# A change to a kernel

A Trainium2 kernel in Tile. Each change is traced through the code before it is run; then its result is given, and at the end why.

## The inputs

From the reference program:

~~~python
kernel_name = 'mk_macaron_d2_jaxref_r4_c1d1af'
~~~

The reference program's inputs, by name, type and shape:

~~~text
L0_attn_x: float32 [8, 1024, 256]
L0_attn_Wqkv_w: float32 [768, 256]
L0_attn_Wqkv_b: float32 [768]
L0_attn_out_w: float32 [256, 256]
L0_attn_out_b: float32 [256]
L0_attn_gamma_raw: float32 [16]
L0_ffn_w_gate: float32 [704, 256]
L0_ffn_w_up: float32 [704, 256]
L0_ffn_w_down: float32 [256, 704]
L1_attn_w_q: float32 [256, 256]
L1_attn_w_k: float32 [256, 256]
L1_attn_w_v: float32 [256, 256]
L1_attn_w_o: float32 [256, 256]
L1_attn_gate: float32 [16]
L1_attn_memories: float32 [4, 16, 16, 16]
L1_attn_memory_norms: float32 [4, 16, 16]
L1_ffn_W1: float32 [1024, 256]
L1_ffn_b1: float32 [1024]
L1_ffn_W2: float32 [256, 1024]
L1_ffn_b2: float32 [256]
~~~

## The kernel

This version passes the check below. Parts that the changes do not touch are left out, as marked.

~~~python
from contextlib import ExitStack
from types import SimpleNamespace
import concourse.bass as bass
import concourse.tile as tile
from concourse import mybir
from concourse.masks import make_identity
from concourse._compat import with_exitstack
F32 = mybir.dt.float32
F32R = mybir.dt.float32r
I32 = mybir.dt.int32
AF = mybir.ActivationFunctionType
ALU = mybir.AluOpType
AX = mybir.AxisListType
PSUM = bass.MemoryType.PSUM
P = 128
D = 256
H = 16
HD = 16
HT = 8
G = 4
TG = G * P
# ... lines 22 to 24 left out
FP4_MAGIC = 2.0**22 - 64.0
FP4_LEAST = 1.25 * FP4_MAGIC
# ... lines 27 to 54 left out
):
    nc = tc.nc
    NB, S, _ = x.shape
    NG = NB * S // TG
    GB = S // TG
    CB = S // P
    NI = w_gate.shape[0]
# ... lines 62 to 66 left out
    NHALF = NI // 2
    NW = 2 * NI // P
    x_v = x.rearrange("b s d -> (b s) d").rearrange("(g t p) d -> g p t d", t=G, p=P)
    out_v = out.rearrange("b s d -> (b s) d").rearrange("(g t p) d -> g p t d", t=G, p=P)
    const = ctx.enter_context(tc.tile_pool(name="const", bufs=1))
    xpool = ctx.enter_context(tc.tile_pool(name="xpool", bufs=1))
    xn_pool = ctx.enter_context(tc.tile_pool(name="xn_pool", bufs=1))
    ln_pool = ctx.enter_context(tc.tile_pool(name="ln_pool", bufs=2))
# ... lines 75 to 85 left out
    quarters = [(w_gate, 0), (w_up, 0), (w_gate, NHALF), (w_up, NHALF)]
    def load_rows(eng, n0, n1):
        at, end = n0 * P, n1 * P
        while at < end:
            (w, row), off = quarters[at // NHALF], at % NHALF
            n = min(NHALF - off, end - at)
# ... lines 92 to 105 left out
    X = []
    for g in range(NG):
        xg = xpool.tile([P, G, D], F32, name=f"x_{g}")
        X.append(xg)
# ... lines 110 to 116 left out
    wd_n = raw.tile([P, 2, NI], F32, name="wd_n")
    for g in range(1, NG):
        nc.sync.dma_start(out=X[g], in_=x_v[g])
# ... lines 120 to 147 left out
    ones = const.tile([P, P], F32, name="ones")
    nc.gpsimd.memset(ones, 1.0)
    tri = const.tile([P, P], F32, name="tri")
    nc.gpsimd.affine_select(
        out=tri, in_=ones, pattern=[[1, P]], compare_op=ALU.is_ge, fill=0.0, base=0,
# ... lines 153 to 155 left out
    nc.gpsimd.affine_select(
        out=blk8, in_=ones[:, 0:HT], pattern=[[-HD, HT]], compare_op=ALU.is_ge, fill=0.0, base=0,
# ... lines 158 to 164 left out
    nc.vector.tensor_reduce(
        pm, blk8.rearrange("p (h e) -> p e h", e=2), AX.X, ALU.add
# ... lines 167 to 169 left out
        def pin(ins):
            e = ins.ins.engine
            if e in last:
                tc.add_manual_dep(
                    ins.ins, last[e].name,
                    mybir.DependencyInfo(
                        mybir.DependencyClass.NoSync, mybir.DependencyReason.DATA
                    ),
                    reason="order",
                )
            if not loose:
                last[e] = ins.ins
            return ins
# ... lines 183 to 189 left out
    pin, behind = order_keeper()
    def tile_stats(xt, mv):
        st = ln_pool.tile([P, 6], F32, tag="ln_s1", name="ln_s1")
        pin(nc.vector.bn_stats(out=st, in_=xt))
        pin(nc.vector.bn_aggr(out=mv, in_=st))
    def norm_terms(mv, r, b):
        n = mv.shape[1]
        va = ln_pool.tile([P, n], F32, tag="ln_va", name="ln_va", bufs=1)
        def seed():
            pin(nc.vector.tensor_scalar(va, mv[:, :, 1], LN_EPS, None, ALU.add))
# ... lines 200 to 204 left out
            pin(nc.vector.tensor_scalar(b, mv[:, :, 0], -1.0, None, ALU.mult))
# ... lines 206 to 211 left out
    def statistics(sizes, dues):
        mv = ln_pool.tile([P, NG * G, 2], F32, tag="ln_mv", name="ln_mv")
        lr = ln_pool.tile([P, NG * G], F32, tag="ln_r", name="ln_r")
        lb = ln_pool.tile([P, NG * G], F32, tag="ln_b", name="ln_b")
        def work(g0, size):
            out = []
            for n in range(G * g0, G * (g0 + size)):
                out.append(lambda n=n: tile_stats(X[n // G][:, n % G, :], mv[:, n, :]))
            n = slice(G * g0, G * (g0 + size))
            terms = []
            def term(k):
                if not terms:
                    terms.extend(norm_terms(mv[:, n, :], lr[:, n], lb[:, n]))
# ... lines 225 to 228 left out
        for size in sizes:
            size = min(size, NG - g0)
# ... lines 231 to 238 left out
            begun, g0 = due, g0 + size
        def advance(u):
            for share in plan.get(u, ()):
                share()
        def normalize(dst, g, only=None, pin=lambda ins: ins, apart=False):
            def centred(j):
                n = G * g + j
                pin(
                    nc.scalar.activation(
                        dst[:, j, :], X[g][:, j, :], AF.Identity, bias=lb[:, n : n + 1]
                    )
                )
            def scaled(j):
                n = G * g + j
                pin(
                    nc.scalar.activation(
                        dst[:, j, :], dst[:, j, :], AF.Copy, scale=lr[:, n : n + 1]
                    )
                )
            tiles = range(G) if only is None else (only,)
            if apart:
                for j in tiles:
                    centred(j)
            for j in tiles:
                if not apart:
                    centred(j)
                scaled(j)
        return SimpleNamespace(
            mv=mv, lr=lr, first=first, advance=advance, normalize=normalize
        )
# ... lines 269 to 275 stand in the diff
            (GB + 3, 3, 4, NG), [max(0, G * (g - GB) - 4) for g in range(NG)]
        ),
    }
    begun = {}
    def begin(kind, left):
        if kind not in begun:
            ln = statistics(*PLANS[kind])
            begun[kind] = [ln, list(ln.first)]
        ln, shares = begun[kind]
        for _ in range(-(-len(shares) // left)):
            shares.pop(0)()
        if left == 1:
            xn = xn_pool.tile([P, G, D], F32, tag="xn", name="xn")
            ln.normalize(xn, 0)
            begun[kind] = (ln, xn)
    def fp4_scale(v, pool, mul, pin):
        vb = v.rearrange("p (b k) -> p b k", k=16)
        np_, nb, _ = vb.shape
        am = pool.tile([P, nb], F32, tag="q_am", name="q_am")[:np_]
        pin(nc.vector.tensor_reduce(am, vb, AX.X, ALU.max, apply_absolute_value=True))
        sc = pool.tile([P, nb], F32, tag="q_sc", name="q_sc")[:np_]
        pin(nc.vector.tensor_scalar(sc, am, -1.0 / 6.0, -1e-12, ALU.mult, ALU.min))
        rs = pool.tile([P, nb], F32, tag="q_rs", name="q_rs")[:np_]
        pin(nc.vector.tensor_scalar(rs, sc, -FP4_TIE, None, ALU.mult))
        pin(nc.vector.reciprocal(rs, rs))
        pin(mul.tensor_tensor(vb, vb, rs[:, :, None].to_broadcast([np_, nb, 16]), ALU.mult))
        return sc
    def fp4_round(v, sc, pool, mul, pin):
        vb = v.rearrange("p (b k) -> p b k", k=16)
        np_, nb, _ = vb.shape
        mg = pool.tile([P, nb * 16], F32, tag="q_mg", name="q_mg")[:np_]
        nc.scalar.activation(mg, v, AF.Abs, scale=FP4_MAGIC)
        pin(nc.vector.scalar_tensor_tensor(v, mg, FP4_LEAST, v, ALU.max, ALU.add))
        pin(nc.vector.scalar_tensor_tensor(v, mg, FP4_LEAST, v, ALU.max, ALU.subtract))
        pin(mul.tensor_tensor(vb, vb, sc[:, :, None].to_broadcast([np_, nb, 16]), ALU.mult))
    def transpose_group(src, dst, psum, tag, both_act=False, pin=lambda ins: ins):
        for k in range(2):
            pt = psum.tile([P, TG], F32, tag=tag, name="pt")
            for j in range(G):
                pin(
                    nc.tensor.transpose(
                        pt[:, j * P : (j + 1) * P], src[:, j, k * P : (k + 1) * P], ident
                    )
                )
            if k == 0 or both_act:
                nc.scalar.copy(dst[:, k, :], pt)
            else:
                pin(nc.vector.tensor_copy(dst[:, k, :], pt))
    def fp4_first(xn, mg, pool):
        v = xn.rearrange("p t d -> p (t d)")
        vb = v.rearrange("p (b k) -> p b k", k=16)
        nb = G * D // 16
        wide = [P, nb, 16]
        am = pool.tile([P, nb], F32, tag="q0_am", name="q_am")
        pin(nc.vector.tensor_reduce(am, vb, AX.X, ALU.max, apply_absolute_value=True))
        sc = pool.tile([P, nb], F32, tag="q0_sc", name="q_sc")
        pin(nc.vector.tensor_scalar(sc, am, -1.0 / 6.0, -1e-12, ALU.mult, ALU.min))
        rs = pool.tile([P, nb], F32, tag="q0_rs", name="q_rs")
# ... lines 334 to 345 stand in the diff
    with (
        tc.tile_pool(name="prep_ps", bufs=2, space=PSUM, side="right") as prep_ps,
        tc.tile_pool(name="prep_pq", bufs=1, space=PSUM, side="right") as prep_pq,
        tc.tile_pool(name="prep_q", bufs=2, side="right") as prep_q,
    ):
        qp0 = prep_pq.tile([P, 2, 512], F32, name="qp0")
        mg0 = prep_pq.tile([P, 1024], F32, name="mg0")
        mg1 = prep_pq.tile([P, 1024], F32, name="mg1")
        A0.dec = w_a0.tile([P, 4, 4, P], F32, name="dec")
        A0.gq = w_a0.tile([P, 2, P], F32, name="gq")
        A0.gk = w_a0.tile([P, H], F32, name="gk")
        A0.gs = w_a0.tile([P, 2], F32, name="gs")
        ea = prep_q.tile([P, H + 2], F32, name="ea", bufs=1)
        def log_decays():
            pin(nc.scalar.activation(gsig, gsig, AF.Sigmoid))
            pin(nc.scalar.activation(ea, A0.lng, AF.Abs))
            pin(nc.scalar.activation(ea, ea, AF.Exp, scale=-1.0))
            pin(nc.scalar.activation(ea, ea, AF.Ln, bias=1.0))
        ii = prep_q.tile([P, P], I32, name="ii", bufs=1)
        df = prep_q.tile([P, P], F32, name="df", bufs=1)
        nc.gpsimd.iota(ii, pattern=[[1, P]], base=0, channel_multiplier=-1)
        nc.gpsimd.tensor_copy(df, ii)
        nc.gpsimd.tensor_scalar(df, df, 0.0, 1.0, ALU.max, ALU.mult)
        ii2 = prep_q.tile([P, P], I32, name="ii2", bufs=1)
        tf = prep_q.tile([P, P], F32, name="tf", bufs=1)
        nc.gpsimd.iota(ii2, pattern=[[1, P]], base=1, channel_multiplier=0)
        nc.gpsimd.tensor_copy(tf, ii2)
        ii3 = prep_q.tile([P, 1], I32, name="ii3", bufs=1)
        sf = prep_q.tile([P, 1], F32, name="sf", bufs=1)
        nc.gpsimd.iota(ii3, pattern=[[0, 1]], base=P - 1, channel_multiplier=-1)
        nc.gpsimd.tensor_copy(sf, ii3)
        def factors():
            pin(nc.vector.scalar_tensor_tensor(A0.lng, A0.lng, 0.0, ea, ALU.min, ALU.subtract))
            pin(nc.scalar.activation(A0.gk, A0.lng[:, 0:H], AF.Exp, scale=sf))
            pin(nc.scalar.activation(A0.gs, A0.lng[:, H : H + 2], AF.Exp, scale=float(P)))
            for m in range(2):
                pin(
                    nc.scalar.activation(
                        A0.gq[:, m, :], tf, AF.Exp, scale=A0.lng[:, H + m : H + m + 1]
                    )
                )
        def decays(heads):
            for h in heads:
                pin(
                    nc.scalar.activation(
                        A0.dec[:, h % HT // 2, h // HT * 2 + h % 2, :], df, AF.Exp,
                        scale=A0.lng[:, h : h + 1],
                    )
                )
        def scale_part(v, bank, at, cuts):
# ... lines 396 to 399 left out
            pin(nc.vector.tensor_reduce(am, vb, AX.X, ALU.max, apply_absolute_value=True))
# ... lines 401 to 404 left out
            sc = prep_q.tile([P, nb], F32, tag="q_sc", name="q_sc", bufs=3)
            pin(nc.scalar.copy(sc, sp))
            out = []
            for b0, b1 in zip(cuts, cuts[1:]):
# ... lines 409 to 414 left out
                def magnitude(mg, part=part):
                    nm = 16 * (part.stop - part.start)
                    pin(
                        nc.scalar.activation(
                            mg[:, :nm], v[:, 16 * part.start : 16 * part.stop], AF.Abs,
                            scale=FP4_MAGIC,
                        )
                    )
                def round_part(mg, part=part, wide=wide):
                    vp = v[:, 16 * part.start : 16 * part.stop]
                    mg = mg[:, : 16 * wide[1]]
                    for op in (ALU.add, ALU.subtract):
                        pin(nc.vector.scalar_tensor_tensor(vp, mg, FP4_LEAST, vp, ALU.max, op))
                    pin(
                        nc.gpsimd.tensor_tensor(
                            vb[:, part], vb[:, part], sc[:, part, None].to_broadcast(wide),
# ... lines 431 to 433 left out
                out.append((magnitude, round_part))
# ... lines 435 to 437 left out
        def weights_turn(n0, n1):
            pts = []
            for k in range(2):
# ... lines 441 to 448 left out
                pts.append(pt)
# ... lines 450 to 453 left out
        ln = statistics(*PLANS["start"])
# ... lines 455 to 459 left out
        for share in ln.first:
            share()
        xn = xn_pool.tile([P, G, D], F32, tag="xn", name="xn")
        ln.normalize(xn, 0, pin=pin, apart=True)
        round_a(mg0)
        copied_a = weights_turn(0, 3)
        round_b(mg1)
        factors()
        decays(range(0, 3))
        ((mag_x, round_x),) = scale_part(
            xn.rearrange("p t d -> p (t d)"), 0, 128, (0, G * D // 16)
        )
        decays(range(3, 8))
        mag_x(mg0)
        copied_a()
        copied_b = weights_turn(3, 6)
        (mag_c, round_c), (mag_d, round_d) = scale_part(rows(6, NW), 1, 128, (0, 48, 80))
        decays(range(8, 12))
        mag_c(mg1)
        copied_b()
        round_x(mg0)
        mag_d(mg0)
        decays(range(12, H))
        for k in range(2):
            pt = prep_ps.tile([P, TG], F32, tag="pt", name="pt")
            for j in range(G):
                pin(
                    nc.tensor.transpose(
                        pt[:, j * P : (j + 1) * P], xn[:, j, k * P : (k + 1) * P], ident
                    )
                )
            pin(nc.scalar.copy(xt_0[:, k, :], pt))
        round_c(mg1)
        copied_c = weights_turn(6, 9)
# ... lines 494 to 499 stand in the diff
        wd_sc[c] = fp4_scale(wd_n[:, c, :], raw, nc.gpsimd, pin)
    def prep_down(c):
        fp4_round(wd_n[:, c, :], wd_sc.pop(c), raw, nc.gpsimd, pin)
    def prep_down_turn(ps, tag):
        for i, (k0, kn) in enumerate(DCH):
            pt = ps.tile([P, D], F32, tag=tag, name="ptd")
            for c in range(2):
                pin(
                    nc.tensor.transpose(
                        pt[:kn, c * P : (c + 1) * P], wd_n[:, c, k0 : k0 + kn], ident
                    )
                )
            pin(nc.scalar.copy(wd[:kn, i, :], pt[:kn, :]))
    def load_a0():
        A0.wqkv = w_a0.tile([P, 2, 3 * D], F32, name="wqkv")
        A0.ow = w_a0.tile([P, 2, D], F32, name="ow")
        A0.bq = w_a0.tile([P, 2], F32, name="bq")
        A0.bk = w_a0.tile([P, 2], F32, name="bk")
        A0.bv = w_a0.tile([P, D], F32, name="bv")
        A0.ob = w_a0.tile([P, D], F32, name="ob")
        nc.sync.dma_start(out=A0.bv, in_=wqkv_b[2 * D : 3 * D].partition_broadcast(P))
        nc.sync.dma_start(out=A0.ob, in_=out_b.partition_broadcast(P))
        A0.bqp = w_a0.tile([P, 2, 2], F32, name="bqp")
        nc.sync.dma_start(out=A0.wqkv, in_=wqkv_t.rearrange("(k p) n -> p k n", p=P))
        nc.sync.dma_start(out=A0.ow, in_=out_w_t.rearrange("(k p) n -> p k n", p=P))
        nc.sync.dma_start(out=A0.bq, in_=wqkv_b[0:D].rearrange("(m p) -> p m", p=P))
        nc.sync.dma_start(out=A0.bk, in_=wqkv_b[D : 2 * D].rearrange("(m p) -> p m", p=P))
    def prep_decay(r):
        for me in range(4):
# ... lines 529 to 535 left out
    def prep_ternary(w, raw_w, prep, ps, tag):
# ... lines 537 to 540 left out
        def sums():
            pin(
                nc.vector.tensor_reduce(
                    ab, raw_w.rearrange("p k n -> p (k n)"), AX.X, ALU.add,
# ... lines 545 to 547 left out
        def total():
            pa = ps.tile([P, 1], F32, tag=tag, name="pa")
            pin(nc.tensor.matmul(pa, lhsT=ones, rhs=ab, start=True, stop=True))
            pin(nc.vector.tensor_scalar(rc, pa, 1.0 / (P * n), 1e-8, ALU.mult, ALU.max))
            pin(nc.vector.reciprocal(rc, rc))
        def rounded(q):
# ... lines 554 to 558 left out
            pin(
                nc.vector.scalar_tensor_tensor(
                    w[:, part, :].rearrange("p k n -> p (k n)"), wf, 0.5, lo,
                    ALU.is_gt, ALU.subtract,
# ... lines 563 to 576 left out
                    memb[:, c, :, e, :], mem_d[:, c], pm[:, e : e + 1], 1.0, ALU.mult, ALU.mult
                )
        nc.gpsimd.memset(nrmb, 0.0)
        nc.gpsimd.memset(dblk, 0.0)
        for c in range(2):
            nc.gpsimd.tensor_copy(dblk[:, c, c * HT : (c + 1) * HT], blk8)
            for m in range(NM):
                nc.gpsimd.tensor_scalar(
                    nrmb[:, c, :, c, m, :], blk8.rearrange("p (r e) -> p r e", e=2),
                    nrm_d[:, c, m : m + 1], 1.0, ALU.mult, ALU.mult,
                )
        nc.vector.tensor_scalar(gneg, gsig, -1.0, 1.0, ALU.mult, ALU.add)
        nc.vector.tensor_copy(
            gsr.rearrange("p r c e -> p c r e"),
            gsig.rearrange("p (c r e) -> p c r e", c=2, e=2),
        )
    def ffn_fp4(prepare, after):
        with ExitStack() as st:
            lnp = st.enter_context(tc.tile_pool(name="f0_ln", bufs=2))
            hp = st.enter_context(tc.tile_pool(name="f0_h", bufs=3))
            ps_t = st.enter_context(tc.tile_pool(name="f0_pt", bufs=2, space=PSUM))
            ps_h = st.enter_context(tc.tile_pool(name="f0_ph", bufs=2, space=PSUM))
            ps_o = st.enter_context(tc.tile_pool(name="f0_po", bufs=1, space=PSUM))
            ps_q = st.enter_context(tc.tile_pool(name="f0_pq", bufs=1, space=PSUM))
            xts, hs, hts = {}, {}, {}
            raw_w_stack, raw_w = ExitStack(), {}
            ln, xts[0] = begun.pop("fp4")
            qp = ps_q.tile([P, 1024], F32, name="qp")
            def norm(g, tiles):
                if 0 in tiles:
# ... lines 607 to 612 stand in the diff
            def scale(v, pool, at):
                vb = v.rearrange("p (b k) -> p b k", k=16)
                _, nb, _ = vb.shape
                am, sp = qp[:, at : at + nb], qp[:, at + nb : at + 2 * nb]
                pin(nc.vector.tensor_reduce(am, vb, AX.X, ALU.max, apply_absolute_value=True))
                pin(nc.vector.tensor_scalar(sp, am, -1.0 / 6.0, -1e-12, ALU.mult, ALU.min))
                rs = pool.tile([P, nb], F32, tag="q_rs", name="q_rs")
                pin(nc.vector.tensor_scalar(rs, sp, -FP4_TIE, None, ALU.mult))
                pin(nc.vector.reciprocal(rs, rs))
                sc = pool.tile([P, nb], F32, tag="q_sc", name="q_sc")
                copies.append(lambda: pin(nc.scalar.copy(sc, sp)))
                pin(
                    nc.gpsimd.tensor_tensor(
                        vb, vb, rs[:, :, None].to_broadcast([P, nb, 16]), ALU.mult
                    )
                )
                return sc
            def magnitudes(v, mg):
                pin(nc.scalar.activation(mg, v, AF.Abs, scale=FP4_MAGIC))
            def round_(v, sc, mg):
                for op in (ALU.add, ALU.subtract):
                    pin(nc.vector.scalar_tensor_tensor(v, mg, FP4_LEAST, v, ALU.max, op))
                vb = v.rearrange("p (b k) -> p b k", k=16)
                pin(
                    nc.gpsimd.tensor_tensor(
                        vb, vb, sc[:, :, None].to_broadcast(list(vb.shape)), ALU.mult
                    )
                )
            def turn_products(xn):
                xt = lnp.tile([P, 2, TG], F32, tag="xt", name="xt")
                pts = []
                for k in range(2):
# ... lines 645 to 651 left out
                    pts.append(pt)
# ... lines 653 to 656 left out
            def products(i, q, of_up, ps):
                g, j = divmod(i, G)
                for k in range(2):
                    pin(
                        nc.tensor.matmul(
                            ps,
                            lhsT=xts[g][:, k, j * P : (j + 1) * P],
                            rhs=wgu[:, k, (2 * q + of_up) * NHALF : (2 * q + of_up + 1) * NHALF],
# ... lines 665 to 668 left out
            def gated(h, q, pg, pu):
                sg = hp.tile([P, NHALF], F32, tag="sg", name="sg")
                pin(nc.scalar.activation(sg, pg, AF.Silu))
                pin(
                    nc.vector.tensor_tensor(
                        h[:, q * NHALF : (q + 1) * NHALF], sg, pu, ALU.mult
                    )
                )
            def turn(i):
                h, _ = hs.pop(i)
                ht = hp.tile([P, len(DCH), P], F32, tag="ht", name="ht", bufs=HT_BUFS)
# ... lines 680 to 689 left out
            def down(i, ps=ps_o, tag="po"):
                g, j = divmod(i, G)
                ht = hts.pop(i)
# ... lines 693 to 701 left out
                        )
                    )
                pin(
                    nc.vector.scalar_tensor_tensor(
                        X[g][:, j, :], po, 0.5, X[g][:, j, :], ALU.mult, ALU.add
                    )
                )
            def prepared(i):
                if i in (1, 3):
                    prep_down_scale(i // 2)
                elif i in (2, 4):
                    prep_down(i // 2 - 1)
                if i == DOWN:
                    raw_stack.close()
                    load_a0()
                if i % G == 3 and i < 5 * G and i > G:
                    prep_decay(i // G - 1)
                for k, i0 in enumerate((7, 27)):
                    w = (w1, w2)[k]
                    if i == i0:
                        pool = raw_w_stack.enter_context(tc.tile_pool(name="raw_w", bufs=1))
                        raw_w[0] = pool.tile(list(w.shape), F32, name="raw_w")
                        nc.sync.dma_start(
                            out=raw_w[0], in_=(w1_t, w2_t)[k].rearrange("(k p) n -> p k n", p=P)
                        )
                        raw_w[1] = prep_ternary(w, raw_w[0], pool, ps_t, "pt")
                    if i0 < i <= i0 + 16 and i % G == i0 % G:
                        raw_w[1][(i - i0) // G - 1]()
                    if i == i0 + 16:
                        raw_w_stack.close()
# ... lines 732 to 740 stand in the diff
                    copied()
                for q in range(2):
                    if i < NT:
                        pg = ps_h.tile([P, NHALF], F32, tag="pg", name="pg", bufs=1)
                        pu = ps_h.tile([P, NHALF], F32, tag="pu", name="pu")
                        products(i, q, 0, pg)
                        if q == 1 and j == 3 and ahead:
                            xts[g + 1], copied = turn_products(xts[g + 1][0])
                        products(i, q, 1, pu)
                        gated(h, q, pg, pu)
# ... lines 751 to 778 stand in the diff
                        )
                    ln.advance(i)
                    if NT - 18 <= i < NT - 2:
                        begin(after, NT - 2 - i)
                if prepare and i == DOWN:
                    prep_down_turn(ps_t, "pt")
                if prepare and i < DOWN + 3:
                    k = 2 * (i - DOWN)
                    for n in range(max(k, 0), min(k + 2, i - 2)):
                        down(n, *((ps_t, "pt") if n % 2 else ()))
                elif 0 <= i - 3 < NT:
                    down(i - 3)
                if prepare:
                    prepared(i)
    def ffn_ternary(last, after=None):
        with ExitStack() as st:
            lnp = st.enter_context(tc.tile_pool(name="f1_ln", bufs=2))
            hp = st.enter_context(tc.tile_pool(name="f1_h", bufs=2))
            tp = st.enter_context(tc.tile_pool(name="f1_t", bufs=4))
            ps_t = st.enter_context(tc.tile_pool(name="f1_pt", bufs=2, space=PSUM))
            ps_h = st.enter_context(tc.tile_pool(name="f1_ph", bufs=4, space=PSUM))
            ps_o = st.enter_context(tc.tile_pool(name="f1_po", bufs=2, space=PSUM))
            xns, xts, hs = {}, {}, {}
            ln, xns[0] = begun.pop("ternary")
            loose.append("ternary")
            def norm(g):
                xn = xn_pool.tile([P, G, D], F32, tag="xn", name="xn")
                for j in range(G):
                    n = G * g + j
                    pin(
                        nc.vector.tensor_scalar(
                            xn[:, j, :], X[g][:, j, :], ln.mv[:, n, 0:1], ln.lr[:, n : n + 1],
                            ALU.subtract, ALU.mult,
# ... lines 812 to 814 left out
            def biased(j, g):
                xj = X[g][:, j, :]
                pin(nc.vector.tensor_tensor(xj, xj, b2h, ALU.add))
            def norm_turn(g):
                xn = xns.pop(g)
                xh = lnp.tile([P, 2, TG], F32R, tag="xh", name="xh")
                xl = lnp.tile([P, 2, TG], F32R, tag="xl", name="xl")
                for k in range(2):
# ... lines 823 to 828 left out
                    pin(
                        nc.vector.tensor_tensor(
                            xl[:, k, :], pt, xh[:, k, :].bitcast(F32), ALU.subtract
                        )
                    )
                xts[g] = (xh, xl)
            def hidden(g, between):
                xh, xl = xts.pop(g)
                hh = hp.tile([P, NF, TG], F32R, tag="hh", name="hh")
                hl = hp.tile([P, NF, TG], F32R, tag="hl", name="hl")
                for f in range(NF):
# ... lines 840 to 852 left out
                    pin(
                        nc.vector.tensor_tensor(
                            hl[:, f, :], hf, hh[:, f, :].bitcast(F32), ALU.subtract
# ... lines 856 to 861 left out
                hs[g] = (hh, hl)
            def down(g):
                hh, hl = hs.pop(g)
                for j in range(G):
# ... lines 866 to 875 left out
                    pin(
                        nc.vector.scalar_tensor_tensor(
                            X[g][:, j, :], po, 0.5, X[g][:, j, :], ALU.mult, ALU.add
                        )
                    )
                    if last and g == NG - 1:
                        nc.sync.dma_start(out=out_v[g][:, j, :], in_=X[g][:, j, :])
                if last and g < NG - 1:
                    nc.sync.dma_start(out=out_v[g], in_=X[g])
            for g in range(NG + 2):
                between = []
                if g < NG:
                    norm_turn(g)
                    if g + 1 < NG:
                        between.append(lambda: norm(g + 1))
                    between.append(lambda: ln.advance(g))
                    if after and g >= NG - 6:
                        between.append(lambda: begin(after, NG - g))
                if 0 <= g - 1 < NG:
# ... lines 895 to 898 left out
                if 0 <= g - 2 < NG:
                    down(g - 2)
            loose.pop()
    def score_products(pin, kt, qz, sc, r):
        rows = slice(32 * r, 32 * r + 32)
        for m in range(2):
            pin(
                nc.tensor.matmul(
                    sc[:, m, :], lhsT=kt[rows, m, :], rhs=qz[rows, m], start=True, stop=True
                )
            )
    def weigh_score(pin, sc, weight, ap):
        at = ap.tile([P, 4, P], F32, tag="at", name="at")
        pin(
            nc.vector.tensor_tensor(
                at, sc.rearrange("p m (e t) -> p (m e) t", e=2), weight, ALU.mult
# ... lines 915 to 917 left out
    def spaced_values(pool):
        out = []
        for n in range(4):
            vz = pool.tile([P, HT, 3, HD], F32, name=f"vz_{n}")
            nc.gpsimd.memset(vz[:, :, 1, :], 0.0)
            out.append(vz)
# ... lines 924 to 937 left out
        after = sp.tile([P, 2, 2, HD], F32, tag="state", name="state")
# ... lines 939 to 989 left out
    def attn_decay(after):
        with ExitStack() as st:
            lnp = st.enter_context(tc.tile_pool(name="a0_ln", bufs=2))
# ... lines 993 to 997 left out
            ps_s = st.enter_context(tc.tile_pool(name="a0_ps", bufs=4, space=PSUM))
            ps_m = st.enter_context(tc.tile_pool(name="a0_pm", bufs=2, space=PSUM))
            xns, proj, state, chunk, ys = {}, {}, {}, {}, {}
            ln, xns[0] = begun.pop("decay")
            vzs = spaced_values(vp)
            later = []
            def norm(g):
                xn = xn_pool.tile([P, G, D], F32, tag="xn", name="xn")
                ln.normalize(xn, g)
                xns[g] = xn
            def norm_turn(g):
                xt = lnp.tile([P, 2, TG], F32, tag="xt", name="xt")
                transpose_group(xns.pop(g), xt, ps_b, "pb", both_act=True, pin=pin)
                qz = lnp.tile([P, 2, 2, TG], F32, tag="qz", name="qz")
                qg = lnp.tile([P, 2, TG], F32, tag="qg", name="qg")
                kt = lnp.tile([P, 2, TG], F32, tag="kt", name="kt")
                proj[g] = (xt, qz, qg, kt)
            def project(g, m, of_q, ps=ps_b, tag="pb"):
# ... lines 1016 to 1019 left out
                if not of_q:
                    nc.scalar.activation(
                        kt[:, m, :], pp, AF.Identity, bias=A0.bk[:, m : m + 1], scale=QK_SCALE
                    )
                    return
                for e in range(2):
                    nc.scalar.activation(
                        qz[:, m, e, :], pp, AF.Identity,
                        bias=A0.bqp[:, e, m : m + 1], scale=pm[:, e : e + 1],
# ... lines 1029 to 1040 left out
                later.append(decayed)
# ... lines 1042 to 1083 left out
            n = NG * G
            for i in range(n + 3):
                if i == 0:
                    norm_turn(0)
                    for m in range(2):
                        for of_q in (True, False):
                            project(0, m, of_q, ps_s, "sc")
# ... lines 1091 to 1094 left out
                if i < n and j == 0:
                    pin(
                        nc.gpsimd.tensor_tensor(
                            X[g], X[g], A0.ob[:, None, :].to_broadcast([P, G, D]), ALU.add
                        )
                    )
                if 0 <= a < n:
# ... lines 1102 to 1105 left out
                    for r in range(4):
                        sc = ps_s.tile([P, 2, 2 * P], F32, tag="sc", name="sc")
                        score_products(pin, kt[:, :, cols], qz[:, :, :, cols], sc, r)
                        scs.append(sc)
                if 0 <= b < n:
                    vz_b, ats, before, qg_b = chunk.pop(b)
# ... lines 1112 to 1118 left out
                    ys[b] = yt
                if 0 <= a < n:
                    ats = [weigh_score(pin, scs[r], A0.dec[:, r], ap) for r in range(4)]
                    before = state.pop(a, None)
                    if kd is not None:
                        pst = ps_m.tile([P, 2, 2, HD], F32, tag="pm", name="pst")
                        state_products(pin, kd, vz, pst)
                        kept = None
                        if before is not None:
                            kept = sp.tile([P, 2, 2, HD], F32, tag="kept", name="kept")
                            pin(
                                nc.vector.tensor_tensor(
                                    kept, before,
                                    A0.gs[:, :, None, None].to_broadcast([P, 2, 2, HD]),
                                    ALU.mult,
                                )
                            )
                        state[i] = state_update(pin, pst, kept, sp)
                    chunk[a] = (vz, ats, before, qg)
                ahead = i < n and g + 1 < NG
                if ahead and j == 0:
                    norm_turn(g + 1)
                if i < n:
                    keys(i)
                    if ahead:
                        project(g + 1, j // 2, j % 2 == 0)
                    if j == 3 and g + 2 < NG:
                        norm(g + 2)
                    ln.advance(i)
                if n - 16 <= i < n - 4:
# ... lines 1149 to 1157 stand in the diff
                    yt = ys.pop(c)
                    po = ps_m.tile([P, D], F32, tag="pm", name="po")
                    whole(
                        pin, po,
                        [(yt[:, m, :], A0.ow[:, m, :]) for m in range(2)],
                    )
                    def added(po=po, xc=X[c // G][:, c % G, :]):
                        pin(nc.vector.tensor_tensor(xc, po, xc, ALU.add))
                    later.insert(0, added)
            settle()
    def attn_memory(after):
        with ExitStack() as st:
            lnp = st.enter_context(tc.tile_pool(name="a1_ln", bufs=2))
            bp = st.enter_context(tc.tile_pool(name="a1_b", bufs=GB + 2))
            cp = st.enter_context(tc.tile_pool(name="a1_c", bufs=2))
            ap = st.enter_context(tc.tile_pool(name="a1_at", bufs=5))
            sp = st.enter_context(tc.tile_pool(name="a1_s", bufs=3))
            vp = st.enter_context(tc.tile_pool(name="a1_v", bufs=1))
            ps_s = st.enter_context(tc.tile_pool(name="a1_ps", bufs=4, space=PSUM))
            ps_n = st.enter_context(tc.tile_pool(name="a1_pn", bufs=1, space=PSUM))
            xns, proj, sums, mix, state, chunk, ys = {}, {}, {}, {}, {}, {}, {}
            ksum, carry = {}, {}
            vzs = spaced_values(vp)
            ln, xns[0] = begun.pop("memory")
            NR = 4 * 2 * NM * 2
            NQ = NR + H
            def bank(n, shape, name):
                return ps_n.tile(shape, F32, tag=f"b{n}", name=name)
            def norm(g):
                xn = xn_pool.tile([P, G, D], F32, tag="xn", name="xn")
                ln.normalize(xn, g)
                xns[g] = xn
            def norm_turn(g, banks, both_act=True):
                xt = bp.tile([P, 2, TG], F32, tag="xt", name="xt")
                xn = xns.pop(g)
# ... lines 1193 to 1207 left out
            def project(g, m, of_q, pp):
# ... lines 1209 to 1213 left out
                ee = lnp.tile([P, TG], F32, tag="ee", name="ee")
                nc.scalar.activation(ee, pp, AF.Relu, scale=-1.0)
                nc.scalar.activation(ee, ee, AF.Exp, scale=-1.0)
# ... lines 1217 to 1226 left out
            def running_sum(g, m):
                sk = proj[g][2]
                kc = lnp.tile([P, TG], F32, tag=f"kc_{m}", name="kc", bufs=1)
                pin(
                    nc.vector.tensor_tensor_scan(
                        kc, ones[:, 0:1].to_broadcast([P, TG]), sk[:, m, :],
# ... lines 1233 to 1236 left out
                if (g + 1) % GB:
                    carry[m] = lnp.tile([P, 1], F32, tag=f"carry_{m}", name="carry")
                    nc.gpsimd.tensor_copy(carry[m], kc[:, TG - 1 : TG])
            def divisors(g, pr):
                xt, sq, sk = proj[g]
                for c in range(2):
                    nrm = nrmb[:, c].rearrange("p r c m e -> p (r c m e)")
                    for n, (w, q) in enumerate(
                        ((nrm[:, 0:32], sq[:, c, :]), (nrm[:, 32:64], sq[:, c, :]),
                         (dblk[:, c, :], ksum.pop((g, c))))
# ... lines 1247 to 1262 left out
            def weigh(b):
                gs_ = [sums.pop(b * GB + n) for n in range(GB)]
# ... lines 1265 to 1268 left out
                def total():
# ... lines 1270 to 1273 left out
                    pin(nc.vector.tensor_scalar(sb, ones[:NR, :], tot, None, ALU.mult))
# ... lines 1275 to 1279 left out
                def exponents():
                    mx = cp.tile([P, 8, 2], F32, tag="mx", name="mx")
                    pin(
                        nc.vector.tensor_reduce(
                            mx, lv.rearrange("p a m e -> p a e m"), AX.X, ALU.max
                        )
                    )
                    pin(
                        nc.vector.tensor_tensor(
                            lv, lv, mx[:, :, None, :].to_broadcast(wide), ALU.subtract
# ... lines 1290 to 1292 left out
                def shares():
                    sm = cp.tile([P, 8, 2], F32, tag="sm", name="sm")
                    pin(
                        nc.vector.tensor_reduce(
                            sm, lv.rearrange("p a m e -> p a e m"), AX.X, ALU.add
# ... lines 1298 to 1315 left out
            def keys(i, at):
# ... lines 1317 to 1342 left out
                for e in range(2):
                    nc.scalar.activation(
                        qz[:, :, e, :], sq[:, :, cols], AF.Copy, scale=pm[:, e : e + 1]
# ... lines 1346 to 1371 left out
            n = NG * G
            clamps = []
            held = {}
            for i in range(n + 5):
# ... lines 1376 to 1378 left out
                if i == 0:
                    waiting, late = [], []
                    for u in range(min(GB + 1, NG)):
                        norm_turn(u, (2, 3), False)
                        while late:
                            running_sum(*late.pop(0))
                        if u < GB and u + 1 < NG:
                            xns[u + 1] = xn_pool.tile([P, G, D], F32, tag="xn", name="xn")
                        for v in range(G if u < GB else 1):
                            pp = ps_s.tile([P, TG], F32, tag="sc", name="pq" if v % 2 else "pk")
                            waiting.append((project(u, v // 2, v % 2 == 1, pp), u, v))
                            if u < GB and u + 1 < NG:
                                nv = G * (u + 1) + v
                                pin(
                                    nc.vector.tensor_scalar(
                                        xns[u + 1][:, v, :], X[u + 1][:, v, :],
                                        ln.mv[:, nv, 0:1], ln.lr[:, nv : nv + 1],
                                        ALU.subtract, ALU.mult,
                                    )
                                )
                            if len(waiting) > 1 or u == GB:
                                elu, *at_ = waiting.pop(0)
                                elu()
                                if at_ == [u, 2]:
                                    late.append((u, 1))
                                elif at_[1] % 2 == 0:
                                    running_sum(at_[0], at_[1] // 2)
                        if u:
                            if waiting and waiting[0][1] == u - 1:
                                waiting.pop(0)[0]()
# ... lines 1409 to 1415 left out
                    if NG == GB:
                        clamps += divisors(NG - 1, bank(0, [P, TG], "pr"))
                    while clamps:
                        clamps.pop(0)()
# ... lines 1420 to 1427 left out
                def scored(r):
                    if 0 <= a < n:
                        scs[r] = ps_s.tile([P, 2, 2 * P], F32, tag="sc", name="sc")
# ... lines 1431 to 1472 left out
                divide = j == 3 and t < NG
                if divide:
                    clamps += divisors(t, bank(3, [P, TG], "pr"))
                if 0 <= a < n:
# ... lines 1477 to 1483 left out
                    before = state.pop(a, None)
                    if kd is not None:
                        grown = sp.tile([P, 2, 2, HD], F32, tag="state", name="state")
                        for e_ in range(2):
                            nc.scalar.activation(
                                grown[:, :, e_, :], pst[:, :, e_, :], AF.Copy,
                                scale=pm[:, e_ : e_ + 1],
# ... lines 1491 to 1499 left out
                if "sum" in held:
                    running_sum(*held.pop("sum"))
                if i < n:
                    ln.advance(i)
# ... lines 1504 to 1518 left out
                if 0 <= d < n:
                    y = ys.pop(d).rearrange("p (m h) i -> p m (h i)", m=2)
                    for m in range(2):
                        pin(nc.tensor.transpose(pyt[:, m, :], y[:, m, :], ident))
                if 0 <= c < n:
                    nt, mo_c, rw_c = chunk.pop(c)
# ... lines 1525 to 1545 left out
                if clamps:
                    clamps.pop(0)()
# ... lines 1548 to 1551 left out
                if i < n and last < NG:
# ... lines 1553 to 1558 left out
                def output():
                    yt = ys.pop(e)
                    po = bank(1, [P, D], "po")
                    whole(pin, po, [(yt[:, m, :], wo[:, m, :]) for m in range(2)])
                    xe = X[e // G][:, e % G, :]
# ... lines 1564 to 1572 left out
                if i < n and j == 2 and t + 1 < NG:
# ... lines 1574 to 1580 left out
                if i < n and j == 1 and t + 1 < NG:
# ... lines 1582 to 1585 left out
    attn_decay("fp4")
# ... lines 1587 to 1636 left out
~~~

## The check

Each version is built for the chip and then run in the instruction-level simulator with its race detector on. The run must end, and the outputs must be finite and agree with the reference within bounds. A version can fail by a data race, a semaphore race, a deadlock, NaN or inf, wrong values, a read of memory that it has not written, or a refusal by the build. The simulator fills memory that was never written with NaN and refuses most reads of bytes that still belong to an earlier tile. Tile gives a tile its slot at its first write; tiles of one tag take their slots in the order in which the code first writes them, while other ready work may be reordered; a deadlock over slots is found when the kernel is built. The race detector takes semaphore waits and drains, with what follows from them, as order. Queue order serves between TensorE's matmuls and transposes, except in the row-tile case below; on another engine it does not order a compute instruction's write after an earlier compute instruction's read, whatever the distance. It also counts as data races, when nothing orders them, two engines on one PSUM bank and 32-partition quadrant, reads included; two matmuls from different row tiles of one tiling mode into one bank and quadrant; and two Pool instructions in which different Q7 cores both read or both write the same 16 partitions, the cores being counted from each operand's start partition. A wait on an engine's compute instruction covers its earlier compute instructions. Most reads of SBUF or PSUM bytes last written under another tensor's name are refused, padding included.

## Change 1, to the kernel above

~~~diff
--- before.py
+++ after.py
@@ -269,7 +269,7 @@
     NT = NG * G
     PLANS = {
         "start": ((2, 1, 1, 4, 4, 4), [max(0, G * (g - 1)) for g in range(NG)]),
-        "fp4": ((2, 4, 4, 4, 2), [max(0, G * (g - 1)) for g in range(NG)]),
+        "fp4": ((2, 1, 1, 4, 4, 4), [max(0, G * (g - 1)) for g in range(NG)]),
         "decay": ((2, 2, 4, 4, 4), [max(0, G * g - 5) for g in range(NG)]),
         "ternary": ((2, 2, 4, 4, 4), [max(0, g - 1) for g in range(NG)]),
         "memory": (
@@ -334,12 +334,13 @@
         pin(nc.vector.tensor_scalar(rs, sc, -FP4_TIE, None, ALU.mult))
         pin(nc.vector.reciprocal(rs, rs))
         nc.gpsimd.tensor_tensor(vb, vb, rs[:, :, None].to_broadcast(wide), ALU.mult)
-        nc.scalar.activation(mg, v, AF.Abs, scale=FP4_MAGIC)
+        def magnitudes():
+            nc.scalar.activation(mg, v, AF.Abs, scale=FP4_MAGIC)
         def round_it():
             for op in (ALU.add, ALU.subtract):
                 pin(nc.vector.scalar_tensor_tensor(v, mg, FP4_LEAST, v, ALU.max, op))
             nc.gpsimd.tensor_tensor(vb, vb, sc[:, :, None].to_broadcast(wide), ALU.mult)
-        return round_it
+        return magnitudes, round_it
     wgu = w_f0.tile([P, 2, 2 * NI], F32, name="wgu")
     xt_0 = raw.tile([P, 2, TG], F32, name="xt_0")
     wd = w_f0.tile([P, len(DCH), D], F32, name="wd")
@@ -494,6 +495,7 @@
         round_d(mg0)
         copied_c()
         weights_turn(9, NW)()
+        pin(nc.scalar.activation(ea[:, 0:1], ones[:, 0:1], AF.Silu))
         begun["fp4"] = (ln, xt_0)
     wd_sc = {}
     def prep_down_scale(c):
@@ -607,6 +609,7 @@
                     xts[g] = xn_pool.tile([P, G, D], F32, tag="xn", name="xn")
                 for n in tiles:
                     ln.normalize(xts[g], g, n, pin)
+            halves = []
             copies = []
             DOWN = 5
             HT_BUFS = DOWN if prepare else 3
@@ -732,9 +735,22 @@
                 if i == 44:
                     with behind():
                         prep_memory()
+            xn1 = lnp.tile([P, G, D], F32, tag="xn1", name="xn1", bufs=1)
+            for j in range(G):
+                n = G + j
+                pin(
+                    nc.vector.tensor_scalar(
+                        xn1[:, j, :], X[1][:, j, :], ln.mv[:, n, 0:1], ln.lr[:, n : n + 1],
+                        ALU.subtract, ALU.mult,
+                    )
+                )
+            v1 = xn1.rearrange("p t d -> p (t d)")
+            sc1 = fp4_scale(v1, lnp, nc.gpsimd, pin)
+            xts[1] = (xn1,)
             for i in range(NT + 3):
                 g, j = divmod(i, G)
                 ahead = g + 1 < NG
+                quantize = ahead and g > 0
                 h = hp.tile([P, NI], F32, tag="h", name="h") if i < NT else None
                 if i == 0 and not prepare:
                     xts[0], copied = turn_products(xts[0])
@@ -751,28 +767,42 @@
                     if q == 0:
                         if copies:
                             copies.pop(0)()
-                        if i < NT and j == 1 and ahead:
+                        if i < NT and j == 1 and quantize:
                             norm(g + 1, (2,))
                     elif i < NT and j == 3 and ahead:
                         copied()
-                    if 0 < i <= NT and q == (1 if j == 3 else 0):
+                    if 0 < i < NT and q == (1 if j == 3 else 0):
                         magnitudes(hs[i - 1][0], qp[:, 0:NI])
-                if i < NT and ahead and j < 2:
+                    if i == NT - 1:
+                        half = h[:, q * NHALF : (q + 1) * NHALF]
+                        halves.append((half, scale(half, hp, NI + q * NHALF // 8)))
+                    if i == NT:
+                        if q == 1:
+                            copies.pop(0)()
+                        half, sc = halves.pop(0)
+                        mg = qp[:, q * NHALF : (q + 1) * NHALF]
+                        magnitudes(half, mg)
+                        round_(half, sc, mg)
+                if i == 0:
+                    mg = lnp.tile([P, G * D], F32, tag="q_mg", name="q_mg", bufs=1)
+                    magnitudes(v1, mg)
+                    round_(v1, sc1, mg)
+                if i < NT and quantize and j < 2:
                     norm(g + 1, ((0, 1), (3,))[j])
-                if i < NT and j == 2 and ahead:
+                if i < NT and j == 2 and quantize:
                     copies.pop(0)()
                     xn, sc = xts[g + 1]
                     v = xn.rearrange("p t d -> p (t d)")
                     mg = lnp.tile([P, G * D], F32, tag="q_mg", name="q_mg", bufs=1)
                     magnitudes(v, mg)
                     round_(v, sc, mg)
-                if 0 < i <= NT:
+                if 0 < i < NT:
                     round_(*hs[i - 1], qp[:, 0:NI])
                 if 0 <= i - 2 < NT:
                     turn(i - 2)
                 if i < NT:
-                    hs[i] = (h, scale(h, hp, NI))
-                    if j == 1 and ahead:
+                    hs[i] = (h, scale(h, hp, NI) if i < NT - 1 else None)
+                    if j == 1 and quantize:
                         xn = xts[g + 1]
                         xts[g + 1] = (
                             xn, scale(xn.rearrange("p t d -> p (t d)"), lnp, NI + 88)
@@ -1149,9 +1179,11 @@
                     begin(after, n - 4 - i)
                 if i == n - 3:
                     mg = lnp.tile([P, 2, TG], F32, tag="kt", name="mg")
-                    round_it = fp4_first(
+                    magnitudes, round_it = fp4_first(
                         begun["fp4"][1], mg.rearrange("p k n -> p (k n)"), cp
                     )
+                if i == n - 2:
+                    magnitudes()
                 if i == n - 1:
                     round_it()
                 if 0 <= c < n:
~~~

### Trace

1. The diff, hunk by hunk.
- H1: `PLANS["fp4"]` sizes become (2, 1, 1, 4, 4, 4); touches the schedule of `ln_mv`, `ln_r`, `ln_b` writes.
- H2: `fp4_first` defers its `Abs` into `magnitudes()`; touches `mg`, `v`.
- H3: one `Silu` writes `ea[:, 0:1]` from `ones[:, 0:1]`.
- H4: new list `halves`.
- H5: new SBUF tile `xn1` ([P, 4, 256] fp32, `bufs=1`), `fp4_scale` in `lnp` (tags `q_am`, `q_sc`, `q_rs`), `xts[1] = (xn1,)`, flag `quantize`.
- H6: group 1 is rounded at i = 0 (tag `q_mg`); g = 0 skips `norm`; the last tile is quantized in two halves through PSUM `qp`; the `copies` queue is fed differently.
- H7: `magnitudes()` is called at i = n - 2 in `attn_decay`.

2. H1. The new sizes equal those of "start", with the same dues, and sum to 16, as did (2, 4, 4, 4, 2). `size = min(size, NG - g0)` clips them. The first batch stays at 2 groups. Smaller later batches are due at `G * (g - 1)`, and `norm(g + 1, ...)` first runs at i = 4g, which is the due of g + 1. The dues are unchanged, so the deadlines line up as for "start".

3. H5, who writes `ln.mv[:, n]` and `ln.lr[:, n]` for n = 4..7 before the loop? The first size is 2, covering n = 0..7. For "start", `for share in ln.first: share()` runs; for "fp4", `begin` pops all shares by `left == 1`. Lines 231 to 238, which fill `first`, are left out. `begin` normalizes group 0 straight after `first`, so `first` holds the opening batch, and that batch spans two groups by its printed size. The instruction has two fp32 pointer scalars, one dtype, as the Trainium skill, "DVE: scalar operands, raw-bit mode, write accounting and state across instructions", requires. It computes (x - mean) * r, matching `centred` and `scaled` with `b` = -mean. `X[1]` is final: the previous phase ends in `settle()`.

4. H5, tags. `fp4_scale` gives nb = 1024 / 16 = 64 and all-SBUF operands, so the GpSimd multiply is legal and starts at partition 0 on every operand. `sc1` takes one of two `q_sc` slots in `lnp` and is last read at i = 0. The next `lnp` `q_sc` is made at i = 5, so no slot cycle forms. `xts[1][0]` at i = 3, q = 1 is `xn1`, rounded at i = 0. `q_mg` at i = 0 has the same shape and `bufs=1` as at i = 6. Growth is 4096 B for `xn1` plus 512 B for `q_am`; pool totals cannot be formed, since lines 75 to 85 are left out.

5. H6, the `copies` queue; line 751 is context (`if q == 0`) and loops over `for q`.
- i = 0: q = 0 finds it empty; the end appends h0.
- i = 1: pops h0; appends h1; no xn scale, as `quantize` is false.
- i = 2: pops h1; the j == 2 pop is skipped; appends h2.
- i = 5: pops h4; appends h5, x. i = 6: pops h5, then x, then rounds `xts[2]`.
- Last group: `ahead` is false, so there are no x entries.
- i = NT - 1: q = 0 pops h(NT-2), appends half 0; q = 1 appends half 1; the end appends nothing.
- i = NT: q = 0 pops half 0, then rounds it; q = 1 pops half 1, then rounds it.
Every pop has an entry and each `sc` is written before its `round_`. For g = 1, `norm(2, (0, 1))` at i = 4, `(2,)` and `(3,)` at i = 5 cover all four tiles.

6. H6, columns of `qp`. The constant `NI + 88` is 2 * nb for h, so nb = 44, NI = 704, NHALF = 352, which agrees with NW = 11 and cuts (0, 48, 80) over rows 6..11. `q * NHALF // 8` is 0 or 44. Half 0 has nb = 22: `am` 704..725, `sp` 726..747. Half 1: `am` 748..769, `sp` 770..791. Both are under 792 and under 1024. Since 352 = 22 * 16, the 16-blocks are those of the whole h, and the values are the same.

7. Does half 0 overwrite the pending scale of h(NT-2)? That `sp` lies at 748..791, and its copy is popped at i = NT - 1, q = 0, before either half is scaled. Half 1 writes 748..791 later in program order; Tile tracks the write after ScalarE's read. Half 0's `sp` at 726..747 is untouched by half 1. Magnitudes write only 0..703. No scale is lost.

8. Last trips of `mg`. NT - 1 has j = 3, so at q = 1 `magnitudes(hs[NT-2][0], qp[:, 0:NI])` runs, and `round_(*hs[i - 1], ...)` follows since `0 < i < NT`. At i = NT the halves write 0..351 and 352..703 after that read. `hs[NT-1] = (h, None)`; `turn(NT-1)` at i = NT + 1 discards the second item and reads the rounded h. `scale` at q follows `gated(h, q, ...)`, which writes that half.

9. Bank collisions. The Trainium skill, "PSUM — Partial Sum Buffer", states that two engines on one bank and quadrant collide even on disjoint columns. ScalarE writing 352..703 spans both banks of `qp` while VectorE reads 0..351 in bank 0. All are accesses to one tile, `qp`, outside any critical section, and Tile serializes same-bank pairs of two engines within a tensor. Each `scalar_tensor_tensor` takes one PSUM input, `mg`. GpSimd touches `rs`, `sc` and h only, all SBUF.

10. Slots in `hp` (`bufs=3`). `q_sc`: h(NT-2), half 0, half 1 are three. First writes come in that order, and the slot half 1 needs was freed by h(NT-3)'s rounding at i = NT - 2. `q_rs` tiles die at their multiply. The `pin` chains follow program order, so their edges point backward only, and with these slots freed by earlier reads they close no cycle here.

11. H3. `ones` is set by `memset`; `ea` was written by `log_decays` and read by `factors()`, both earlier in program order. Tile orders the write after that VectorE read. Nothing reads `ea` afterward, and Silu(1) is finite. The tile lives in `prep_q`, still open at that indent.

12. H2 and H7. At n - 3 the GpSimd multiply scales `v`; at n - 2 `Abs` writes `mg`; at n - 1 `round_it` reads both. The order of data is kept. `mg` takes a `kt` slot of two, first written one trip later. No `norm_turn` follows, as `ahead` is false in the last group, and the older `kt` slot is already free. `begin` completes at i = n - 5, where `left` = 1. The local name `magnitudes` belongs to `attn_decay` alone.

13. Weighing. No fault follows from the printed lines. The riskiest new access is half 1's write of `qp[:, 748:792]` over the scale of h(NT-2); it is closed by `copies.pop(0)()` at q == 0 of i = NT - 1. The open points are SBUF space for `xn1`, about 4.5 KiB per partition, and the unseen filling of `first`. The forecast is a pass, with a refusal for space as the next most likely outcome.

Verdict before the run: it passes the check (chance of passing: 77 in 100).

### Result

The version passed the check. It also gave the right result on a Trainium2 chip.

## Why change 1 passed

A near version read memory that it had not written, or went out of bounds:

~~~text
RuntimeError: Attempt to read data for sbuf tensor q_sc_4504 (id: 658) accessed memory that's potentially conflicting with
  - q_sc_4402 (line 625, id: 644)
~~~

From that version to this one:

~~~diff
--- before.py
+++ after.py
@@ -778,4 +778,6 @@
                         halves.append((half, scale(half, hp, NI + q * NHALF // 8)))
                     if i == NT:
+                        if q == 1:
+                            copies.pop(0)()
                         half, sc = halves.pop(0)
                         mg = qp[:, q * NHALF : (q + 1) * NHALF]
~~~

`scale` allocates `sc` under tag `q_sc` but defers its only write, `nc.scalar.copy(sc, sp)`, into `copies`. So each `round_` that takes its `sc` from `scale` needs its copy popped first (rule from the code). The change splits the last tile into two halves at i = NT - 1, and each half appends one copy. At i = NT the existing pop under `if q == 0` writes half 0's `sc`. Half 1's is written only by `if q == 1: copies.pop(0)()`, just before `halves.pop(0)` and `round_(half, sc, mg)`.

The near version lacks those two lines, so half 1's `sc` is written only by the q == 0 pop at i = NT + 1, after the GpSimd multiply in `round_` reads it. The message fits: a read of `q_sc_4504` conflicts with `q_sc_4402`, another `q_sc` tile whose bytes the slot still holds. The message does not name the halves, but half 1's `sc` is the only one whose copy the near version pops after its read, and line 625 is where `scale` makes `sc`, so the other tile is an earlier scale. Whole tiles never needed the extra pop, since each appends one copy that the next trip's q == 0 pop writes. On a chip (not run for the near version), 352 of the 704 columns of the last h would be multiplied by stale bytes.

The trace in hindsight. The forecast was right. Step 5 decided it: it ran `copies` to i = NT and found the q = 1 pop writing half 1's `sc` before its rounding. Step 13 ranked another access as riskiest, the overwrite of `qp[:, 748:792]`, which the q == 0 pop does close. Step 4 says "Growth is 4096 B for `xn1` plus 512 B for `q_am`", but `fp4_scale` in `lnp` also makes `q_sc` and `q_rs`; those tags already exist there at nb = 64, so the figure stands. Step 3's reason that `X[1]` is final, "the previous phase ends in `settle()`", holds only for the call that follows `attn_decay`; in the call fed by `begun["fp4"] = (ln, xt_0)` no such phase precedes, and `X[1]` comes from its load. Steps 2 and 3 rested on left-out lines filling `plan` and `first`; step 6 inferred NI = 704. The pass settles space and `first`.

To carry over. Where a tile's only write is deferred into a queue of closures and a change adds entries to that queue, run appends and pops by hand through the last trips and confirm that each tile's write is popped before its first read.
